# A change to a kernel

A Trainium2 kernel in raw Bass. Each change is traced through the code before it is run; then its result is given, and at the end why.

## The inputs

From the reference program:

~~~python
kernel_name = 'mk_dlrm_tower_d1_rec_r8_65f806'
~~~

The reference program's inputs, by name, type and shape:

~~~text
dense_ctx: float32 [512, 16]
ids: int32 [512, 8]
tbl_0: float32 [12500, 1024]
tbl_1: float32 [1250, 1024]
tbl_2: float32 [1000, 1024]
tbl_3: float32 [12500, 1024]
tbl_4: float32 [1000, 1024]
tbl_5: float32 [1250, 1024]
tbl_6: float32 [1250, 1024]
tbl_7: float32 [1250, 1024]
W_top1: float32 [1040, 512]
b_top1: float32 [512]
W_top2: float32 [512, 256]
b_top2: float32 [256]
W_top3: float32 [256, 1]
L0_rec_Wn1: float32 [1024, 1024]
L0_rec_bn1: float32 [1024]
L0_rec_Wn2: float32 [1024, 1024]
L0_rec_bn2: float32 [1024]
L0_rec_Wa1: float32 [2048, 1024]
L0_rec_ba1: float32 [1024]
L0_rec_Wa2: float32 [1024, 1024]
L0_rec_ba2: float32 [1024]
L0_rec_Wo1: float32 [2048, 1024]
L0_rec_bo1: float32 [1024]
L0_rec_Wo2: float32 [1024, 1024]
L0_rec_bo2: float32 [1024]
L0_rec_not_idx: int32 [2]
L0_rec_and_pairs: int32 [2, 2]
L0_rec_or_pairs: int32 [1, 2]
~~~

## The kernel

This version passes the check below. Parts that the changes do not touch are left out, as marked.

~~~python
from contextlib import ExitStack
import concourse.bass as bass
from concourse import mybir
P = 128
F32 = mybir.dt.float32
F32R = mybir.dt.float32r
I32 = mybir.dt.int32
ALU = mybir.AluOpType
ACT = mybir.ActivationFunctionType
AX = mybir.AxisListType
SCRATCH = 4096
N_NAT = 6
N_RAW = 4
N_SPLIT = 2
KG = 4
N_SLOTS = 8
def logic_tower(nc, dense, ids, fields, table, first_row, Wn1, Wn2, Wa1, Wa2, Wo1, Wo2, Wt1, Wt2, bias_rows, out):
    B, NF = ids.shape
    H = Wn1.shape[0]
    ND = dense.shape[1]
    T1, T2 = Wt1.shape[1], Wt2.shape[1]
    BT, KT = B // P, H // P
    M1, M2 = T1 // P, T2 // P
    N_BIAS = bias_rows.shape[0]
    assert B == 512 and KT == 2 * KG and M1 == KG and NF == 8 and ND <= P
    S_NOT1, S_NOT2, S_AND1, S_OR1, S_MIX, S_TOP1 = (n * KT for n in range(6))
    S_TOP2 = S_TOP1 + M1
    S_Y = S_TOP2 + M2
    G_NOT1, G_NOT2, G_AND1 = 0, 2 * KT, 4 * KT
    G_OR1, G_MIX, G_TOP1 = G_AND1 + 4 * KT, G_AND1 + 8 * KT, G_AND1 + 12 * KT
# ... lines 31 to 33 left out
    C_W3 = C_T2 + M2
    assert N_BIAS == C_W3 + M2
    U_REM = N_SLOTS * BT
    ring = [u % N_NAT for u in range(2 * BT)] + [u % BT for u in range(2 * BT)]
    ring += [(u + BT) % N_NAT for u in range(4 * BT)]
    nat_use = [ring[:u + 1].count(ring[u]) for u in range(U_REM)]
    nat_prior = [max((v for v in range(u) if ring[v] == ring[u]), default=None) for u in range(U_REM)]
    with ExitStack() as ctx:
        def sb(name, shape, dt):
            return ctx.enter_context(nc.sbuf_tensor(name, shape, dt))
        def sem(name):
            return ctx.enter_context(nc.semaphore(name))
# ... lines 46 to 49 left out
        nat = sb("nat", [P, N_NAT, H], F32)
        w_raw = sb("w_raw", [P, N_RAW, KG, P], F32)
        w_hi = sb("w_hi", [P, N_SPLIT, KG, P], F32R)
        w_lo = sb("w_lo", [P, N_SPLIT, KG, P], F32R)
        ident = sb("ident", [P, P], F32)
        bias = sb("bias", [P, N_BIAS], F32)
        mix_bias = sb("mix_bias", [P, KT], F32)
        rows_i = sb("rows_i", [P, BT, N_SLOTS], I32)
        field_rows_i = sb("field_rows_i", [P, BT, NF], I32)
        rem_e = sb("rem_e", [P, NF], F32)
        rem_t = sb("rem_t", [P, 2], F32)
        one_by_count = sb("one_by_count", [P, 1], F32)
        flags = sb("flags", [P, 2, N_SLOTS], I32)
        rem_rows = tanh_out[:, 0, :, :].rearrange("p k b -> p (k b)").rearrange("p (t h) -> p t h", t=BT)
        rem_sum = tanh_out[:, 1, :, :].rearrange("p k b -> p (k b)").rearrange("p (t h) -> p t h", t=BT)
        setup = and_hidden[:, :, :].rearrange("p k b -> p (k b)")
        used = [0]
        def scratch(n, dt=F32):
            at, used[0] = used[0], used[0] + n
            v = setup[:, at:at + n]
            return v if dt == F32 else v.bitcast(dt)
        ids_i = scratch(BT * NF, I32).rearrange("p (t f) -> p t f", t=BT)
        ids_f = scratch(BT * NF).rearrange("p (t f) -> p t f", t=BT)
# ... lines 73 to 75 left out
        first_f = scratch(NF)
        field_no_i = scratch(NF, I32)
        field_no = scratch(NF)
        is_field = scratch(N_SLOTS * NF).rearrange("p (s f) -> p s f", s=N_SLOTS)
        picked = scratch(BT * N_SLOTS * NF).rearrange("p (t s f) -> p t s f", t=BT, s=N_SLOTS)
        rows_f = scratch(BT * N_SLOTS).rearrange("p (t s) -> p t s", t=BT)
        is_not = scratch(3 * N_SLOTS).rearrange("p (a s) -> p a s", a=3)
        paired = scratch(NF)
        remains = scratch(NF)
# ... lines 85 to 91 left out
        TAIL_W, TAIL_X = KT - 2, KT - 1
        top_out = tanh_out[:, 1, 0:M2, :]
        y_row = tanh_out[0:1, 1, M2, :]
        mm = ctx.enter_context(nc.psum_tensor("mm", [P, 2, 2, B], F32))
        tp = ctx.enter_context(nc.psum_tensor("tp", [P, 2, KT, P], F32))
        rem_dram = nc.dram_tensor("rem_dram", [P, BT, H], F32, kind="Internal").ap()
        ids_in = sem("ids_in")
        fields_in = sem("fields_in")
        first_in = sem("first_in")
        bias_in = sem("bias_in")
        dense_in = sem("dense_in")
        dense_w_in = sem("dense_w_in")
        nat_in = [sem(f"nat_in{n}") for n in range(N_NAT)]
        rem_in = [sem(f"rem_in{n}") for n in range(BT)]
        raw_in = [sem(f"raw_in{n}") for n in range(N_RAW)]
        const_made = sem("const_made")
        setup_step = sem("setup_step")
        rows_ready = sem("rows_ready")
# ... lines 110 to 114 left out
        rem_back = sem("rem_back")
# ... lines 116 to 120 left out
        w_ready = sem("w_ready")
        w_used = sem("w_used")
        transposed = sem("transposed")
        fill_hi = sem("fill_hi")
        filled = sem("filled")
        pair_hi = sem("pair_hi")
        pair_lo = sem("pair_lo")
# ... lines 128 to 133 left out
        evacuated = sem("evacuated")
# ... lines 135 to 139 left out
        def _(sp):
            def granule(w, k_tile, m, g, q):
                if not (isinstance(g, int) and g < N_RAW):
                    sp.wait_ge(w_ready, g - N_RAW + 1)
                src = w[k_tile * P:(k_tile + KG) * P, bass.ds(m * P, P)].rearrange("(k p) n -> p k n", p=P)
                sp.dma_start(w_raw[:, q, :, :], src).then_inc(raw_in[q], 16)
            def two_steps(parts, g0, i):
                for n in range(2 * len(parts)):
                    half, part = divmod(n, len(parts))
                    w, k_tile = parts[part]
                    granule(w, k_tile, i * 2 + half, i * (2 * len(parts)) + (g0 + n), (g0 + n) % N_RAW)
            not1 = [(Wn1, 0), (Wn1, KG)]
            two_steps(not1, G_NOT1, 0)
            with sp.Fori(1, KT // 2) as i:
                two_steps(not1, G_NOT1, i)
            with sp.Fori(0, KT // 2) as i:
                two_steps([(Wn2, 0), (Wn2, KG)], G_NOT2, i)
            with sp.Fori(0, KT // 2) as i:
                two_steps([(Wa1, n * KG) for n in range(4)], G_AND1, i)
            with sp.Fori(0, KT // 2) as i:
                two_steps([(Wo1, n * KG) for n in range(4)], G_OR1, i)
            with sp.Fori(0, KT // 2) as i:
                two_steps([(Wa2, 0), (Wa2, KG), (Wo2, 0), (Wo2, KG)], G_MIX, i)
            with sp.Fori(0, M1 // 2) as i:
                two_steps([(Wt1, 0), (Wt1, KG)], G_TOP1, i)
            for m in range(M2):
                granule(Wt2, 0, m, G_TOP2 + m, (G_TOP2 + m) % N_RAW)
            sp.wait_ge(y_ready, 1)
            sp.dma_start(out.rearrange("b o -> o b"), y_row).then_inc(stored, 16)
            sp.wait_ge(stored, 16)
        @block.gpsimd
        def _(pool):
            pool.iota(field_no_i, pattern=[[1, NF]], base=0, channel_multiplier=0).then_inc(const_made, 1)
            pool.memset(ident[:, :], 0.0).then_inc(const_made, 1)
            pool.memset(rem_sum, 0.0).then_inc(const_made, 1)
            pool.wait_ge(const_made, 3)
            pool.affine_select(out=ident[:, :], in_=ident[:, :], compare_op=ALU.not_equal, fill=1.0, base=0,
                               pattern=[[-1, P]], channel_multiplier=1).then_inc(const_made, 1)
            def gather(u):
                slot, bt = divmod(u, BT)
                if nat_prior[u] is not None:
                    pool.wait_ge(transposed, nat_prior[u] + 1)
                pool.indirect_dma_start(
                    nat[:, ring[u], :], None, table,
                    bass.IndirectOffsetOnAxis(ap=rows_i[:, bt, slot:slot + 1], axis=0)
                ).then_inc(nat_in[ring[u]], 16)
            pool.wait_ge(rows_ready, 1)
            for u in range(2 * BT):
                gather(u)
            pool.wait_ge(rows_ready, 2)
            for f in range(NF):
                for bt in range(BT):
                    if f:
                        pool.wait_ge(rem_used, (f - 1) * BT + bt + 1)
                    pool.indirect_dma_start(
                        rem_rows[:, bt, :], None, table,
                        bass.IndirectOffsetOnAxis(ap=field_rows_i[:, bt, f:f + 1], axis=0)
                    ).then_inc(rem_in[bt], 16)
            pool.wait_ge(rem_used, NF * BT)
            pool.dma_start(rem_dram, rem_sum).then_inc(rem_stored, 16)
            for u in range(2 * BT, U_REM):
                gather(u)
            pool.wait_ge(transposed, U_REM)
            pool.wait_ge(rem_stored, 16)
            pool.dma_start(nat[:, 0:BT, :], rem_dram).then_inc(rem_back, 16)
            pool.memset(nat[:, BT:BT + 2, 0:B], 0.0).then_inc(tail_zeroed, 1)
            pool.wait_ge(tail_zeroed, 1)
            pool.dma_start(dense_nat[:, :, 0:ND], dense.rearrange("(t p) d -> p t d", p=P)).then_inc(dense_in, 16)
            pool.dma_start(dense_w[0:ND, :], Wt1[H:H + ND, :]).then_inc(dense_w_in, 16)
        @block.tensor
        def _(pe):
            def transpose_rows(u, i=0):
                if u < U_REM:
                    pe.wait_ge(nat_in[ring[u]], i * 16 + 16 * nat_use[u])
                    buf = ring[u]
                else:
                    pe.wait_ge(rem_back, 16)
                    buf = u - U_REM
                if u >= 2:
                    pe.wait_ge(filled, i * BT + (u - 1))
                for k in range(KT):
                    last = pe.transpose(tp[:, u % 2, k, :], nat[:, buf, k * P:(k + 1) * P], ident[:, :])
                last.then_inc(transposed, 1)
            def products(bank, wh, wl, x, k, first, last):
                for j, buf in enumerate(x):
                    pe.matmul(bank[:, j, :], wh, x_hi[:, buf, k, :], start=first, stop=False)
                    pe.matmul(bank[:, j, :], wh, x_lo[:, buf, k, :], start=False, stop=False)
                for j, buf in enumerate(x):
                    ins = pe.matmul(bank[:, j, :], wl, x_hi[:, buf, k, :], start=False, stop=last)
                return ins
            def step(t, g, parity, operands, before=None, after=None, q0=0, dense_m=None):
                bank = mm[:, parity, :, :]
                pe.wait_ge(evacuated, t - 1) if not (isinstance(t, int) and t < 2) else None
                if dense_m is not None:
                    pe.wait_ge(tail_ready, 2)
                    cols = slice(dense_m * P, (dense_m + 1) * P)
                    products(bank, x_hi[:, 1, TAIL_W, cols], x_lo[:, 1, TAIL_W, cols], (1,), TAIL_X, True, False)
                n = sum(size for _, size in operands)
                tiles = [(x, k) for x, size in operands for k in range(size)]
                for at, (x, k) in enumerate(tiles):
                    if at % KG == 0:
                        pe.wait_ge(w_ready, g + at // KG + 1)
                    if before and at in before:
                        pe.wait_ge(*before[at])
                    q = (q0 + at // KG) % N_SPLIT
                    ins = products(bank, w_hi[:, q, at % KG, :], w_lo[:, q, at % KG, :], x, k,
                                   at == 0 and dense_m is None, at == n - 1)
                    if at % KG == KG - 1:
                        ins.then_inc(w_used, 1)
                    if after and at in after:
                        transpose_rows(after[at])
            def stage(t0, g0, operands, first, last, before=None):
                granules = sum(size for _, size in operands) // KG
                with pe.Fori(first, last) as i:
                    for half in range(2):
                        step(i * 2 + (t0 + half), i * (2 * granules) + (g0 + half * granules), half, operands, before)
            pe.wait_ge(bias_in, 16)
            pe.wait_ge(const_made, 4)
            pe.transpose(mm[:, 0, 0, 0:N_BIAS], bias_raw[0:N_BIAS, :], ident[0:N_BIAS, 0:N_BIAS]).then_inc(bias_turned, 1)
            for u in range(BT):
                transpose_rows(u)
            pe.wait_ge(bias_ready, 1)
            for x in range(2):
                pe.wait_ge(filled, (x + 1) * BT)
                for k in range(KT):
                    q, kk = divmod(k, KG)
                    pe.wait_ge(w_ready, q + 1)
                    ins = products(mm[:, 0, x:x + 1, :], w_hi[:, q, kk, :], w_lo[:, q, kk, :], (x,), k,
                                   k == 0, k == KT - 1)
                    if x == 1 and kk == KG - 1:
                        ins.then_inc(w_used, 1)
                    if x == 0 and k % 2 == 0:
                        transpose_rows(BT + k // 2)
            nots = [((0, 1), KT)]
            step(1, G_NOT1 + 2, 1, nots)
            stage(S_NOT1, G_NOT1, nots, 1, KT // 2)
            with pe.Fori(0, 2) as i:
                for n in range(BT):
                    step(i * BT + (S_NOT2 + n), i * (2 * BT) + (G_NOT2 + 2 * n), n % 2, [((2, 3), KT)],
                         {KT - 1: (evacuated, S_NOT2)})
                    transpose_rows(2 * BT + n, i)
            pairs = [((0, 1), KT), ((2, 3), KT)]
            before = {k: (pair_lo, 2 * k + 2) for k in range(KT)} | {KT: (filled, 6 * BT)}
            step(S_AND1, G_AND1, 0, pairs, before, after={k: 4 * BT + k for k in range(KT)})
            step(S_AND1 + 1, G_AND1 + 4, 1, pairs)
            stage(S_AND1, G_AND1, pairs, 1, KT // 2 - 1)
            step(S_OR1 - 2, G_OR1 - 8, 0, pairs)
            step(S_OR1 - 1, G_OR1 - 4, 1, pairs, after={KT + k: 6 * BT + k for k in range(KT)})
            stage(S_OR1, G_OR1, [((0,), KT), ((1,), KT)], 0, KT // 2,
                  {0: (filled, 7 * BT), KT: (filled, 8 * BT)})
            mixed = [((2,), KT), ((3,), KT)]
            before = {KT - 1: (and_ready, KT), 2 * KT - 1: (evacuated, S_MIX)}
            step(S_MIX, G_MIX, 0, mixed, before, after={KT + 2 * n: U_REM + n for n in range(BT)})
            pe.wait_ge(dense_in, 16)
            pe.wait_ge(filled, U_REM + BT - 1)
            for bt in range(BT):
                last = pe.transpose(tp[:, 0, bt, :], dense_nat[:, bt, :], ident[:, :])
            last.then_inc(tail_turned, 1)
            step(S_MIX + 1, G_MIX + 4, 1, mixed, before)
            stage(S_MIX, G_MIX, mixed, 1, KT // 2, before)
# ... lines 300 to 308 left out
        def column(c, m):
            return bias[:, bass.ds(m + c, 1)]
        def tile(t, m):
            return t[:, bass.ds(m, 1), :].rearrange("p k b -> p (k b)")
        @block.scalar
        def _(act):
            act.dma_start(ids_i, ids.rearrange("(t p) f -> p t f", p=P)).then_inc(ids_in, 16)
            act.dma_start(fields_i, fields.partition_broadcast(P)).then_inc(fields_in, 16)
            act.dma_start(first_i, first_row.partition_broadcast(P)).then_inc(first_in, 16)
            act.dma_start(bias_raw[0:N_BIAS, :], bias_rows).then_inc(bias_in, 16)
            def split(c, i=0, per=0):
                g = i * per + c
                act.wait_ge(raw_in[c % N_RAW], i * (16 * (per // N_RAW)) + 16 * (c // N_RAW + 1))
                if c >= N_SPLIT:
                    act.wait_ge(w_used, g - N_SPLIT + 1)
                act.activation(w_hi[:, c % N_SPLIT, :, :], w_raw[:, c % N_RAW, :, :], ACT.Copy).then_inc(w_hi_ready, 1)
            def fill(u, buf):
                slot, bt = divmod(u, BT)
                to = x_hi[:, buf, :, bt * P:(bt + 1) * P]
                act.wait_ge(transposed, u + 1)
                if slot < 2:
                    act.activation(to, tp[:, u % 2, :, :], ACT.Copy).then_inc(fill_hi, 1)
                    return
                if slot < 4:
                    with act.If(is_not_field[slot] == 0):
                        act.activation(to, tp[:, u % 2, :, :], ACT.Copy).then_inc(fill_hi, 1)
                    with act.Else():
                        act.sem_inc(fill_hi, 1)
                    return
                with act.If(is_not_field[slot] == 0):
                    act.activation(to, tp[:, u % 2, :, :], ACT.Copy).then_inc(fill_hi, 1)
                with act.Else():
                    of = tanh_out[:, bass.ds(which_not[slot], 1), :, bt * P:(bt + 1) * P]
                    act.activation(to, of.rearrange("p a k b -> p (a k) b"), ACT.Copy).then_inc(fill_hi, 1)
            def to_hidden(bufs, c):
                def evac(m, t, parity):
                    n = len(bufs)
                    for j in range(n):
# ... lines 347 to 354 left out
            def not2_evac(m, t, parity):
                act.wait_ge(rem_stored, 16)
                for j in range(2):
                    last = act.activation(tile(tanh_out[:, j, :, :], m), mm[:, parity, j, :], ACT.Tanh,
                                          bias=column(C_N2, m))
                last.then_inc(evac_act, 1)
                act.wait_ge(evac_act, t + 1)
                for buf in range(2):
                    with act.If(is_not_field[2 + buf] == 1):
                        of = tanh_out[:, bass.ds(which_not[2 + buf], 1), m, :]
                        act.activation(x_hi[:, buf, m, :], of.rearrange("p a b -> p (a b)"), ACT.Copy).then_inc(pair_hi, 1)
                    with act.Else():
                        act.sem_inc(pair_hi, 1)
            def and_evac(m, t, parity):
                act.activation(tile(and_hidden, m), mm[:, parity, 0, :], ACT.Relu, bias=column(C_A1, m))
                act.activation(mm[:, parity, 1, :], mm[:, parity, 1, :], ACT.Relu,
                               bias=column(C_A1, m)).then_inc(evac_act, 1)
            def or_evac(m, t, parity):
                act.activation(tile(x_hi[:, 2, :, :], m), tile(and_hidden, m), ACT.Copy).then_inc(and_hi, 1)
                to_hidden((3,), C_O1)(m, t, parity)
# ... lines 375 to 378 left out
            def step(i, half, t0, g0, granules, evac):
                per = 2 * granules
                c = g0 + half * granules
                for n in range(2, granules + 2):
                    split(c + n, i, per)
                act.wait_ge(w_used, i * per + c + granules)
                evac(i * 2 + half, i * 2 + (t0 + half), half)
            def stage(t0, g0, granules, evac, first=0, last=KT // 2):
                with act.Fori(first, last) as i:
                    for half in range(2):
                        step(i, half, t0, g0, granules, evac)
# ... lines 390 to 398 left out
            for m in range(KT):
                c = G_NOT2 + 2 * m
                split(c + 2)
                split(c + 3)
                act.wait_ge(w_used, c + 2)
                not2_evac(m, S_NOT2 + m, m % 2)
                fill(2 * BT + m, m // BT)
            for u in range(4 * BT, 5 * BT):
                fill(u, 2)
            split(G_AND1 + 2)
            for u in range(5 * BT, 6 * BT):
                fill(u, 3)
            for n in range(3, 6):
                split(G_AND1 + n)
            act.wait_ge(w_used, G_AND1 + 4)
            and_evac(0, S_AND1, 0)
            step(0, 1, S_AND1, G_AND1, 4, and_evac)
            stage(S_AND1, G_AND1, 4, and_evac, 1, KT // 2 - 1)
            step(KT // 2 - 1, 0, S_AND1, G_AND1, 4, and_evac)
            split(G_OR1 - 2)
            split(G_OR1 - 1)
            act.wait_ge(w_used, G_OR1 - 2)
            for u in range(6 * BT, 7 * BT):
                fill(u, 0)
# ... lines 423 to 449 left out
        def _(dve):
            done = [0]
            def link(ins):
                done[0] += 1
                ins.then_inc(setup_step, 1)
                dve.wait_ge(setup_step, done[0])
            dve.wait_ge(fields_in, 16)
            dve.wait_ge(const_made, 3)
            dve.tensor_copy(fields_f, fields_i).then_inc(setup_step, 1)
            dve.tensor_copy(field_no, field_no_i).then_inc(setup_step, 1)
            dve.wait_ge(ids_in, 16)
            dve.wait_ge(first_in, 16)
            dve.tensor_copy(ids_f, ids_i).then_inc(setup_step, 1)
            done[0] = 3
            link(dve.tensor_copy(first_f, first_i))
            dve.tensor_tensor(ids_f, ids_f, first_f.unsqueeze(1).to_broadcast([P, BT, NF]), ALU.add).then_inc(setup_step, 1)
            done[0] = 5
            link(dve.tensor_tensor(is_field, fields_f.unsqueeze(2).to_broadcast([P, N_SLOTS, NF]),
                                   field_no.unsqueeze(1).to_broadcast([P, N_SLOTS, NF]), ALU.is_equal))
            for bt in range(BT):
                last = dve.tensor_tensor(picked[:, bt, :, :], is_field,
                                         ids_f[:, bt, :].unsqueeze(1).to_broadcast([P, N_SLOTS, NF]), ALU.mult)
            link(last)
            link(dve.tensor_reduce(rows_f, picked, AX.X, ALU.add))
            dve.tensor_copy(rows_i[:, :, :], rows_f).then_inc(rows_ready, 1)
            dve.tensor_copy(field_rows_i[:, :, :], ids_f).then_inc(rows_ready, 1)
            link(dve.tensor_reduce(paired, is_field[:, 2:N_SLOTS, :].rearrange("p s f -> p f s"), AX.X, ALU.max))
            link(dve.tensor_scalar(remains, paired, -1.0, 1.0, ALU.mult, ALU.add))
            link(dve.tensor_reduce(other[:, 0:1], remains, AX.X, ALU.add))
            link(dve.tensor_scalar(other[:, 0:1], other[:, 0:1], float((N_SLOTS - 2) // 2), None, ALU.add))
            dve.reciprocal(one_by_count[:, :], other[:, 0:1]).then_inc(setup_step, 1)
            done[0] += 1
            link(dve.tensor_tensor(no_not, is_field[:, 0, :], is_field[:, 1, :], ALU.max))
# ... lines 483 to 500 left out
            dve.scalar_tensor_tensor(mix_bias[:, :], bias[:, C_A2:C_A2 + KT], 2.0, bias[:, C_O2:C_O2 + KT],
                                     ALU.mult, ALU.add).then_inc(bias_ready, 1)
            def split(c, i=0, per=0):
                dve.wait_ge(w_hi_ready, i * per + c + 1)
                dve.tensor_tensor(w_lo[:, c % N_SPLIT, :, :], w_raw[:, c % N_RAW, :, :],
                                  w_hi[:, c % N_SPLIT, :, :].bitcast(F32), ALU.subtract).then_inc(w_ready, 1)
            def fill(u, buf):
                slot, bt = divmod(u, BT)
                cols = slice(bt * P, (bt + 1) * P)
                to, hi = x_lo[:, buf, :, cols], x_hi[:, buf, :, cols].bitcast(F32)
                dve.wait_ge(fill_hi, u + 1)
                if slot < 2:
                    dve.tensor_tensor(to, tp[:, u % 2, :, :], hi, ALU.subtract).then_inc(filled, 1)
                    return
                if slot < 4:
                    with dve.If(is_not_field[slot] == 0):
                        dve.tensor_tensor(to, tp[:, u % 2, :, :], hi, ALU.subtract).then_inc(filled, 1)
                    with dve.Else():
                        dve.sem_inc(filled, 1)
                    return
                with dve.If(is_not_field[slot] == 0):
                    dve.tensor_tensor(to, tp[:, u % 2, :, :], hi, ALU.subtract).then_inc(filled, 1)
                with dve.Else():
                    of = tanh_out[:, bass.ds(which_not[slot], 1), :, cols].rearrange("p a k b -> p (a k) b")
                    dve.tensor_tensor(to, of, hi, ALU.subtract).then_inc(filled, 1)
            def lo_part(buf, m, src):
                return dve.tensor_tensor(tile(x_lo[:, buf, :, :], m), src,
                                         tile(x_hi[:, buf, :, :], m).bitcast(F32), ALU.subtract)
            def to_hidden(bufs):
                def evac(m, t, parity):
                    dve.wait_ge(evac_act, t + 1)
                    for j, buf in enumerate(bufs):
                        last = lo_part(buf, m, mm[:, parity, j, :])
                    last.then_inc(evacuated, 1)
                return evac
            def not2_evac(m, t, parity):
                dve.wait_ge(evac_act, t + 1)
                dve.sem_inc(evacuated, 1)
                for buf in range(2):
                    dve.wait_ge(pair_hi, 2 * m + buf + 1)
                    with dve.If(is_not_field[2 + buf] == 1):
                        of = tanh_out[:, bass.ds(which_not[2 + buf], 1), m, :]
                        dve.tensor_tensor(x_lo[:, buf, m, :], of.rearrange("p a b -> p (a b)"),
                                          x_hi[:, buf, m, :].bitcast(F32), ALU.subtract).then_inc(pair_lo, 1)
                    with dve.Else():
                        dve.sem_inc(pair_lo, 1)
            def and_evac(m, t, parity):
                dve.wait_ge(evac_act, t + 1)
                dve.tensor_tensor(tile(and_hidden, m), tile(and_hidden, m), mm[:, parity, 1, :],
                                  ALU.add).then_inc(evacuated, 1)
# ... lines 551 to 567 left out
            def mix_used(m):
                return m * 4 + (G_MIX + 4)
            def step(i, half, t0, g0, granules, evac):
                per = 2 * granules
                c = g0 + half * granules
                for n in range(2, granules + 2):
                    split(c + n, i, per)
                evac(i * 2 + half, i * 2 + (t0 + half), half)
            def stage(t0, g0, granules, evac, first=0, last=KT // 2):
                with dve.Fori(first, last) as i:
                    for half in range(2):
                        step(i, half, t0, g0, granules, evac)
            def not1_evac(m, t, parity):
# ... lines 581 to 583 left out
                for bt in range(BT):
                    dve.wait_ge(rem_in[bt], m * 16 + 16)
                    dve.scalar_tensor_tensor(rem_sum[:, bt, :], rem_rows[:, bt, :], rem_e[:, bass.ds(m, 1)],
                                             rem_sum[:, bt, :], ALU.mult, ALU.add).then_inc(rem_used, 1)
            split(0)
            split(1)
# ... lines 590 to 593 left out
            stage(S_NOT1, G_NOT1, 2, not1_evac, 1)
            is_not_field = {s: dve.value_load(flags[0:1, 0, s:s + 1], min_val=0, max_val=1) for s in range(2, N_SLOTS)}
            which_not = {s: dve.value_load(flags[0:1, 1, s:s + 1], min_val=0, max_val=1) for s in range(2, N_SLOTS)}
            for m in range(KT):
                split(G_NOT2 + 2 * m + 2)
                split(G_NOT2 + 2 * m + 3)
                not2_evac(m, S_NOT2 + m, m % 2)
                fill(2 * BT + m, m // BT)
            for u in range(4 * BT, 5 * BT):
                fill(u, 2)
            split(G_AND1 + 2)
            for u in range(5 * BT, 6 * BT):
                fill(u, 3)
            for n in range(3, 6):
                split(G_AND1 + n)
            and_evac(0, S_AND1, 0)
            step(0, 1, S_AND1, G_AND1, 4, and_evac)
            stage(S_AND1, G_AND1, 4, and_evac, 1, KT // 2 - 1)
            step(KT // 2 - 1, 0, S_AND1, G_AND1, 4, and_evac)
            split(G_OR1 - 2)
            split(G_OR1 - 1)
            for u in range(6 * BT, 7 * BT):
                fill(u, 0)
            split(G_OR1)
            for u in range(7 * BT, 8 * BT):
                fill(u, 1)
            split(G_OR1 + 1)
            and_evac(KT - 1, S_OR1 - 1, 1)
            dve.wait_ge(evacuated, S_OR1)
            stage(S_OR1, G_OR1, 4, or_evac)
            split(G_MIX + 2)
            split(G_MIX + 3)
            dve.wait_ge(evacuated, S_MIX)
            for bt in range(BT):
                u = U_REM + bt
                part = tanh_out[:, 0, :, bt * P:(bt + 1) * P]
                dve.wait_ge(transposed, u + 1)
                dve.tensor_tensor(part, part, tp[:, u % 2, :, :], ALU.add).then_inc(filled, 1)
            split(G_MIX + 4)
            split(G_MIX + 5)
            dve.wait_ge(filled, U_REM + BT)
            mix_evac(0, S_MIX, 0)
            dve.wait_ge(tail_hi, 1)
            dve.tensor_tensor(x_lo[:, 1, TAIL_X, :], tp[:, 0, 0:BT, :].rearrange("p t b -> p (t b)"),
                              x_hi[:, 1, TAIL_X, :].bitcast(F32), ALU.subtract).then_inc(tail_ready, 1)
            dve.wait_ge(tail_hi, 2)
            dve.tensor_tensor(x_lo[:, 1, TAIL_W, :], dense_w, x_hi[:, 1, TAIL_W, :].bitcast(F32),
# ... lines 641 to 648 left out
def kernel(dense_ctx, ids, tbl_0, tbl_1, tbl_2, tbl_3, tbl_4, tbl_5, tbl_6, tbl_7, W_top1, b_top1, W_top2, b_top2,
# ... lines 650 to 653 left out
    from concourse.bass_utils import run_bass_kernel_spmd
    tables = [tbl_0, tbl_1, tbl_2, tbl_3, tbl_4, tbl_5, tbl_6, tbl_7]
    sizes = [t.shape[0] for t in tables]
    arrays = {
        "dense": dense_ctx,
        "ids": ids,
        "fields": np.concatenate([np.ravel(L0_rec_not_idx), np.ravel(np.transpose(L0_rec_and_pairs)),
                                  np.ravel(L0_rec_or_pairs)]),
        "table": np.concatenate(tables),
        "first_row": np.array([sum(sizes[:n]) for n in range(len(sizes))], np.int32),
        "Wn1": L0_rec_Wn1, "Wn2": L0_rec_Wn2, "Wa1": L0_rec_Wa1, "Wa2": L0_rec_Wa2,
        "Wo1": L0_rec_Wo1, "Wo2": L0_rec_Wo2, "Wt1": W_top1, "Wt2": W_top2,
# ... lines 666 to 670 left out
    aps = {k: nc.dram_tensor(k, v.shape, mybir.dt.from_np(v.dtype), kind="ExternalInput").ap()
           for k, v in arrays.items()}
    out = nc.dram_tensor("out", (ids.shape[0], 1), F32, kind="ExternalOutput").ap()
# ... lines 674 to 676 left out
~~~

## The check

Each version is built for the chip and then run in the instruction-level simulator with its race detector on. The run must end, and the outputs must be finite and agree with the reference within bounds. A version can fail by a data race, a semaphore race, a deadlock, NaN or inf, wrong values, a read of memory that it has not written, or a refusal by the build. The simulator fills memory that was never written with NaN and refuses most reads of bytes that still belong to an earlier tile.

## Change 1, to the kernel above

~~~diff
--- before.py
+++ after.py
@@ -14,6 +14,9 @@
 N_SPLIT = 2
 KG = 4
 N_SLOTS = 8
+N_TURNED = 6
+Q = 4
+R = P // Q
 def logic_tower(nc, dense, ids, fields, table, first_row, Wn1, Wn2, Wa1, Wa2, Wo1, Wo2, Wt1, Wt2, bias_rows, out):
     B, NF = ids.shape
     H = Wn1.shape[0]
@@ -34,10 +37,8 @@
     C_W3 = C_T2 + M2
     assert N_BIAS == C_W3 + M2
     U_REM = N_SLOTS * BT
-    ring = [u % N_NAT for u in range(2 * BT)] + [u % BT for u in range(2 * BT)]
-    ring += [(u + BT) % N_NAT for u in range(4 * BT)]
-    nat_use = [ring[:u + 1].count(ring[u]) for u in range(U_REM)]
-    nat_prior = [max((v for v in range(u) if ring[v] == ring[u]), default=None) for u in range(U_REM)]
+    U_PAIR = 2 * BT
+    X_USES = [sum(u % N_NAT == n for u in range(U_PAIR)) for n in range(N_NAT)]
     with ExitStack() as ctx:
         def sb(name, shape, dt):
             return ctx.enter_context(nc.sbuf_tensor(name, shape, dt))
@@ -54,7 +55,8 @@
         ident = sb("ident", [P, P], F32)
         bias = sb("bias", [P, N_BIAS], F32)
         mix_bias = sb("mix_bias", [P, KT], F32)
-        rows_i = sb("rows_i", [P, BT, N_SLOTS], I32)
+        rows_i = sb("rows_i", [P, BT, 2], I32)
+        quarter_rows = sb("quarter_rows", [P, BT * Q, N_SLOTS - 2], I32)
         field_rows_i = sb("field_rows_i", [P, BT, NF], I32)
         rem_e = sb("rem_e", [P, NF], F32)
         rem_t = sb("rem_t", [P, 2], F32)
@@ -77,8 +79,13 @@
         field_no_i = scratch(NF, I32)
         field_no = scratch(NF)
         is_field = scratch(N_SLOTS * NF).rearrange("p (s f) -> p s f", s=N_SLOTS)
-        picked = scratch(BT * N_SLOTS * NF).rearrange("p (t s f) -> p t s f", t=BT, s=N_SLOTS)
-        rows_f = scratch(BT * N_SLOTS).rearrange("p (t s) -> p t s", t=BT)
+        picked = scratch(BT * 2 * NF).rearrange("p (t s f) -> p t s f", t=BT, s=2)
+        rows_f = scratch(BT * 2).rearrange("p (t s) -> p t s", t=BT)
+        quadrant = scratch(1)
+        q_ids_i = scratch(BT * Q * NF, I32).rearrange("p (t f) -> p t f", f=NF)
+        q_ids_f = scratch(BT * Q * NF).rearrange("p (t f) -> p t f", f=NF)
+        q_picked = scratch(BT * Q * (N_SLOTS - 2) * NF).rearrange("p (t s f) -> p t s f", f=NF, s=N_SLOTS - 2)
+        q_rows_f = scratch(BT * Q * (N_SLOTS - 2)).rearrange("p (t s) -> p t s", s=N_SLOTS - 2)
         is_not = scratch(3 * N_SLOTS).rearrange("p (a s) -> p a s", a=3)
         paired = scratch(NF)
         remains = scratch(NF)
@@ -94,10 +101,21 @@
         y_row = tanh_out[0:1, 1, M2, :]
         mm = ctx.enter_context(nc.psum_tensor("mm", [P, 2, 2, B], F32))
         tp = ctx.enter_context(nc.psum_tensor("tp", [P, 2, KT, P], F32))
+        quarters = table.rearrange("r (i c) -> (r i) c", i=Q)
+        def raw_buf(u):
+            return u % 2
+        def turned_buf(u):
+            n = (u - U_PAIR) % N_TURNED
+            if n >= N_TURNED - 2:
+                return tp[:, n - (N_TURNED - 2), :, :]
+            return nat[:, 2 + n, :].rearrange("p (k b) -> p k b", k=KT)
+        def by_quarter(rows):
+            return rows.rearrange("p (i k c) -> p k i c", i=Q, k=KT)
         rem_dram = nc.dram_tensor("rem_dram", [P, BT, H], F32, kind="Internal").ap()
         ids_in = sem("ids_in")
         fields_in = sem("fields_in")
         first_in = sem("first_in")
+        q_ids_in = sem("q_ids_in")
         bias_in = sem("bias_in")
         dense_in = sem("dense_in")
         dense_w_in = sem("dense_w_in")
@@ -121,6 +139,7 @@
         w_ready = sem("w_ready")
         w_used = sem("w_used")
         transposed = sem("transposed")
+        turned = sem("turned")
         fill_hi = sem("fill_hi")
         filled = sem("filled")
         pair_hi = sem("pair_hi")
@@ -154,7 +173,9 @@
                 two_steps(not1, G_NOT1, i)
             with sp.Fori(0, KT // 2) as i:
                 two_steps([(Wn2, 0), (Wn2, KG)], G_NOT2, i)
-            with sp.Fori(0, KT // 2) as i:
+            for n in range(8):
+                granule(Wa1, (n // 4 * 2 + n % 2) * KG, n // 2 % 2, G_AND1 + n, (G_AND1 + n) % N_RAW)
+            with sp.Fori(1, KT // 2) as i:
                 two_steps([(Wa1, n * KG) for n in range(4)], G_AND1, i)
             with sp.Fori(0, KT // 2) as i:
                 two_steps([(Wo1, n * KG) for n in range(4)], G_OR1, i)
@@ -175,31 +196,41 @@
             pool.wait_ge(const_made, 3)
             pool.affine_select(out=ident[:, :], in_=ident[:, :], compare_op=ALU.not_equal, fill=1.0, base=0,
                                pattern=[[-1, P]], channel_multiplier=1).then_inc(const_made, 1)
-            def gather(u):
+            for i in range(Q):
+                pool.memset(quadrant[i * R:(i + 1) * R, :], float(i)).then_inc(const_made, 1)
+            def gather(rows, tab, index, signal):
+                pool.indirect_dma_start(rows, None, tab,
+                                        bass.IndirectOffsetOnAxis(ap=index, axis=0)).then_inc(signal, 16)
+            def gather_quarters(u):
                 slot, bt = divmod(u, BT)
-                if nat_prior[u] is not None:
-                    pool.wait_ge(transposed, nat_prior[u] + 1)
-                pool.indirect_dma_start(
-                    nat[:, ring[u], :], None, table,
-                    bass.IndirectOffsetOnAxis(ap=rows_i[:, bt, slot:slot + 1], axis=0)
-                ).then_inc(nat_in[ring[u]], 16)
+                if u < U_PAIR + 2:
+                    pool.wait_ge(transposed, U_PAIR)
+                else:
+                    pool.wait_ge(turned, u - U_PAIR - 1)
+                for g in range(Q):
+                    n = bt * Q + g
+                    gather(nat[:, raw_buf(u), g * (H // Q):(g + 1) * (H // Q)], quarters,
+                           quarter_rows[:, n, slot - 2:slot - 1], nat_in[raw_buf(u)])
             pool.wait_ge(rows_ready, 1)
-            for u in range(2 * BT):
-                gather(u)
-            pool.wait_ge(rows_ready, 2)
+            for u in range(U_PAIR):
+                slot, bt = divmod(u, BT)
+                if u >= N_NAT:
+                    pool.wait_ge(transposed, u - N_NAT + 1)
+                gather(nat[:, u % N_NAT, :], table, rows_i[:, bt, slot:slot + 1], nat_in[u % N_NAT])
+            pool.wait_ge(rows_ready, 3)
             for f in range(NF):
                 for bt in range(BT):
                     if f:
                         pool.wait_ge(rem_used, (f - 1) * BT + bt + 1)
-                    pool.indirect_dma_start(
-                        rem_rows[:, bt, :], None, table,
-                        bass.IndirectOffsetOnAxis(ap=field_rows_i[:, bt, f:f + 1], axis=0)
-                    ).then_inc(rem_in[bt], 16)
+                    gather(rem_rows[:, bt, :], table, field_rows_i[:, bt, f:f + 1], rem_in[bt])
+                if f == 0:
+                    gather_quarters(U_PAIR)
+                    gather_quarters(U_PAIR + 1)
             pool.wait_ge(rem_used, NF * BT)
             pool.dma_start(rem_dram, rem_sum).then_inc(rem_stored, 16)
-            for u in range(2 * BT, U_REM):
-                gather(u)
-            pool.wait_ge(transposed, U_REM)
+            for u in range(U_PAIR + 2, U_REM):
+                gather_quarters(u)
+            pool.wait_ge(filled, U_REM)
             pool.wait_ge(rem_stored, 16)
             pool.dma_start(nat[:, 0:BT, :], rem_dram).then_inc(rem_back, 16)
             pool.memset(nat[:, BT:BT + 2, 0:B], 0.0).then_inc(tail_zeroed, 1)
@@ -208,18 +239,19 @@
             pool.dma_start(dense_w[0:ND, :], Wt1[H:H + ND, :]).then_inc(dense_w_in, 16)
         @block.tensor
         def _(pe):
-            def transpose_rows(u, i=0):
-                if u < U_REM:
-                    pe.wait_ge(nat_in[ring[u]], i * 16 + 16 * nat_use[u])
-                    buf = ring[u]
-                else:
-                    pe.wait_ge(rem_back, 16)
-                    buf = u - U_REM
+            def transpose_rows(rows, n):
+                for k in range(KT):
+                    last = pe.transpose(tp[:, n % 2, k, :], by_quarter(rows)[:, k, :, :], ident[:, :])
+                last.then_inc(transposed, 1)
+            def transpose_not(u):
+                pe.wait_ge(nat_in[u % N_NAT], 16 * (u // N_NAT + 1))
                 if u >= 2:
-                    pe.wait_ge(filled, i * BT + (u - 1))
-                for k in range(KT):
-                    last = pe.transpose(tp[:, u % 2, k, :], nat[:, buf, k * P:(k + 1) * P], ident[:, :])
-                last.then_inc(transposed, 1)
+                    pe.wait_ge(filled, u - 1)
+                transpose_rows(nat[:, u % N_NAT, :], u)
+            def transpose_rem(bt):
+                pe.wait_ge(rem_back, 16)
+                pe.wait_ge(filled, U_REM + max(bt - 1, 0))
+                transpose_rows(nat[:, bt, :], bt)
             def products(bank, wh, wl, x, k, first, last):
                 for j, buf in enumerate(x):
                     pe.matmul(bank[:, j, :], wh, x_hi[:, buf, k, :], start=first, stop=False)
@@ -247,7 +279,7 @@
                     if at % KG == KG - 1:
                         ins.then_inc(w_used, 1)
                     if after and at in after:
-                        transpose_rows(after[at])
+                        transpose_rem(after[at])
             def stage(t0, g0, operands, first, last, before=None):
                 granules = sum(size for _, size in operands) // KG
                 with pe.Fori(first, last) as i:
@@ -257,7 +289,7 @@
             pe.wait_ge(const_made, 4)
             pe.transpose(mm[:, 0, 0, 0:N_BIAS], bias_raw[0:N_BIAS, :], ident[0:N_BIAS, 0:N_BIAS]).then_inc(bias_turned, 1)
             for u in range(BT):
-                transpose_rows(u)
+                transpose_not(u)
             pe.wait_ge(bias_ready, 1)
             for x in range(2):
                 pe.wait_ge(filled, (x + 1) * BT)
@@ -269,27 +301,31 @@
                     if x == 1 and kk == KG - 1:
                         ins.then_inc(w_used, 1)
                     if x == 0 and k % 2 == 0:
-                        transpose_rows(BT + k // 2)
+                        transpose_not(BT + k // 2)
             nots = [((0, 1), KT)]
             step(1, G_NOT1 + 2, 1, nots)
             stage(S_NOT1, G_NOT1, nots, 1, KT // 2)
-            with pe.Fori(0, 2) as i:
-                for n in range(BT):
-                    step(i * BT + (S_NOT2 + n), i * (2 * BT) + (G_NOT2 + 2 * n), n % 2, [((2, 3), KT)],
-                         {KT - 1: (evacuated, S_NOT2)})
-                    transpose_rows(2 * BT + n, i)
-            pairs = [((0, 1), KT), ((2, 3), KT)]
-            before = {k: (pair_lo, 2 * k + 2) for k in range(KT)} | {KT: (filled, 6 * BT)}
-            step(S_AND1, G_AND1, 0, pairs, before, after={k: 4 * BT + k for k in range(KT)})
-            step(S_AND1 + 1, G_AND1 + 4, 1, pairs)
-            stage(S_AND1, G_AND1, pairs, 1, KT // 2 - 1)
-            step(S_OR1 - 2, G_OR1 - 8, 0, pairs)
-            step(S_OR1 - 1, G_OR1 - 4, 1, pairs, after={KT + k: 6 * BT + k for k in range(KT)})
+            stage(S_NOT2, G_NOT2, [((2, 3), KT)], 0, KT // 2, {KT - 1: (evacuated, S_NOT2)})
+            for n in range(4):
+                half, parity = divmod(n, 2)
+                if half == 0:
+                    pe.wait_ge(evacuated, S_AND1 + parity - 1)
+                elif parity == 0:
+                    pe.wait_ge(filled, U_PAIR + 4 * BT)
+                for k in range(KT):
+                    g, kk = G_AND1 + 2 * n + k // KG, k % KG
+                    pe.wait_ge(w_ready, g + 1) if kk == 0 else None
+                    pe.wait_ge(pair_lo, 2 * k + 2) if n == 0 else None
+                    ins = products(mm[:, parity, :, :], w_hi[:, g % N_SPLIT, kk, :], w_lo[:, g % N_SPLIT, kk, :],
+                                   (2 * half, 2 * half + 1), k, half == 0 and k == 0, half == 1 and k == KT - 1)
+                    if kk == KG - 1:
+                        ins.then_inc(w_used, 1)
+            stage(S_AND1, G_AND1, [((0, 1), KT), ((2, 3), KT)], 1, KT // 2)
             stage(S_OR1, G_OR1, [((0,), KT), ((1,), KT)], 0, KT // 2,
-                  {0: (filled, 7 * BT), KT: (filled, 8 * BT)})
+                  {0: (filled, U_REM - BT), KT: (filled, U_REM)})
             mixed = [((2,), KT), ((3,), KT)]
             before = {KT - 1: (and_ready, KT), 2 * KT - 1: (evacuated, S_MIX)}
-            step(S_MIX, G_MIX, 0, mixed, before, after={KT + 2 * n: U_REM + n for n in range(BT)})
+            step(S_MIX, G_MIX, 0, mixed, before, after={KT + 2 * n: n for n in range(BT)})
             pe.wait_ge(dense_in, 16)
             pe.wait_ge(filled, U_REM + BT - 1)
             for bt in range(BT):
@@ -316,6 +352,9 @@
             act.dma_start(fields_i, fields.partition_broadcast(P)).then_inc(fields_in, 16)
             act.dma_start(first_i, first_row.partition_broadcast(P)).then_inc(first_in, 16)
             act.dma_start(bias_raw[0:N_BIAS, :], bias_rows).then_inc(bias_in, 16)
+            for i in range(Q):
+                act.dma_start(q_ids_i[i * R:(i + 1) * R, :, :],
+                              ids.rearrange("(t r) f -> r t f", r=R)).then_inc(q_ids_in, 16)
             def split(c, i=0, per=0):
                 g = i * per + c
                 act.wait_ge(raw_in[c % N_RAW], i * (16 * (per // N_RAW)) + 16 * (c // N_RAW + 1))
@@ -325,18 +364,19 @@
             def fill(u, buf):
                 slot, bt = divmod(u, BT)
                 to = x_hi[:, buf, :, bt * P:(bt + 1) * P]
-                act.wait_ge(transposed, u + 1)
                 if slot < 2:
+                    act.wait_ge(transposed, u + 1)
                     act.activation(to, tp[:, u % 2, :, :], ACT.Copy).then_inc(fill_hi, 1)
                     return
+                act.wait_ge(turned, u - U_PAIR + 1)
                 if slot < 4:
                     with act.If(is_not_field[slot] == 0):
-                        act.activation(to, tp[:, u % 2, :, :], ACT.Copy).then_inc(fill_hi, 1)
+                        act.activation(to, turned_buf(u), ACT.Copy).then_inc(fill_hi, 1)
                     with act.Else():
                         act.sem_inc(fill_hi, 1)
                     return
                 with act.If(is_not_field[slot] == 0):
-                    act.activation(to, tp[:, u % 2, :, :], ACT.Copy).then_inc(fill_hi, 1)
+                    act.activation(to, turned_buf(u), ACT.Copy).then_inc(fill_hi, 1)
                 with act.Else():
                     of = tanh_out[:, bass.ds(which_not[slot], 1), :, bt * P:(bt + 1) * P]
                     act.activation(to, of.rearrange("p a k b -> p (a k) b"), ACT.Copy).then_inc(fill_hi, 1)
@@ -402,17 +442,21 @@
                 split(c + 3)
                 act.wait_ge(w_used, c + 2)
                 not2_evac(m, S_NOT2 + m, m % 2)
-                fill(2 * BT + m, m // BT)
-            for u in range(4 * BT, 5 * BT):
-                fill(u, 2)
+                for u in range(U_PAIR + 2 * m, U_PAIR + 2 * m + 2) if m < BT else ():
+                    fill(u, u // BT - 2)
+            fill(16, 2), fill(17, 2), fill(18, 2), fill(19, 2)
             split(G_AND1 + 2)
-            for u in range(5 * BT, 6 * BT):
-                fill(u, 3)
-            for n in range(3, 6):
+            fill(20, 3), fill(21, 3)
+            split(G_AND1 + 3)
+            fill(22, 3), fill(23, 3)
+            for n in range(4, 7):
                 split(G_AND1 + n)
-            act.wait_ge(w_used, G_AND1 + 4)
+            act.wait_ge(w_used, G_AND1 + 6)
             and_evac(0, S_AND1, 0)
-            step(0, 1, S_AND1, G_AND1, 4, and_evac)
+            for n in range(7, 10):
+                split(G_AND1 + n)
+            act.wait_ge(w_used, G_AND1 + 8)
+            and_evac(1, S_AND1 + 1, 1)
             stage(S_AND1, G_AND1, 4, and_evac, 1, KT // 2 - 1)
             step(KT // 2 - 1, 0, S_AND1, G_AND1, 4, and_evac)
             split(G_OR1 - 2)
@@ -466,13 +510,21 @@
             done[0] = 5
             link(dve.tensor_tensor(is_field, fields_f.unsqueeze(2).to_broadcast([P, N_SLOTS, NF]),
                                    field_no.unsqueeze(1).to_broadcast([P, N_SLOTS, NF]), ALU.is_equal))
-            for bt in range(BT):
-                last = dve.tensor_tensor(picked[:, bt, :, :], is_field,
-                                         ids_f[:, bt, :].unsqueeze(1).to_broadcast([P, N_SLOTS, NF]), ALU.mult)
-            link(last)
+            link(dve.tensor_tensor(picked, is_field[:, 0:2, :].unsqueeze(1).to_broadcast([P, BT, 2, NF]),
+                                   ids_f.unsqueeze(2).to_broadcast([P, BT, 2, NF]), ALU.mult))
             link(dve.tensor_reduce(rows_f, picked, AX.X, ALU.add))
             dve.tensor_copy(rows_i[:, :, :], rows_f).then_inc(rows_ready, 1)
             dve.tensor_copy(field_rows_i[:, :, :], ids_f).then_inc(rows_ready, 1)
+            NS = N_SLOTS - 2
+            dve.wait_ge(q_ids_in, 16 * Q)
+            dve.wait_ge(const_made, 4 + Q)
+            link(dve.tensor_copy(q_ids_f, q_ids_i))
+            link(dve.tensor_tensor(q_ids_f, q_ids_f, first_f.unsqueeze(1).to_broadcast([P, BT * Q, NF]), ALU.add))
+            link(dve.tensor_tensor(q_picked, is_field[:, 2:N_SLOTS, :].unsqueeze(1).to_broadcast([P, BT * Q, NS, NF]),
+                                   q_ids_f.unsqueeze(2).to_broadcast([P, BT * Q, NS, NF]), ALU.mult))
+            link(dve.tensor_reduce(q_rows_f, q_picked, AX.X, ALU.add))
+            dve.tensor_scalar(quarter_rows[:, :, :], q_rows_f, float(Q), quadrant[:, 0:1], ALU.mult,
+                              ALU.add).then_inc(rows_ready, 1)
             link(dve.tensor_reduce(paired, is_field[:, 2:N_SLOTS, :].rearrange("p s f -> p f s"), AX.X, ALU.max))
             link(dve.tensor_scalar(remains, paired, -1.0, 1.0, ALU.mult, ALU.add))
             link(dve.tensor_reduce(other[:, 0:1], remains, AX.X, ALU.add))
@@ -504,6 +556,13 @@
                 dve.wait_ge(w_hi_ready, i * per + c + 1)
                 dve.tensor_tensor(w_lo[:, c % N_SPLIT, :, :], w_raw[:, c % N_RAW, :, :],
                                   w_hi[:, c % N_SPLIT, :, :].bitcast(F32), ALU.subtract).then_inc(w_ready, 1)
+            def turn(u):
+                n = u - U_PAIR
+                dve.wait_ge(nat_in[raw_buf(u)], 16 * X_USES[raw_buf(u)] + 16 * Q * (n // 2 + 1))
+                if n >= N_TURNED:
+                    dve.wait_ge(filled, u - N_TURNED + 1)
+                dve.transpose(turned_buf(u).rearrange("p k (g r) -> p g k r", g=Q),
+                              nat[:, raw_buf(u), :].rearrange("p (g k c) -> p g k c", g=Q, k=KT)).then_inc(turned, 1)
             def fill(u, buf):
                 slot, bt = divmod(u, BT)
                 cols = slice(bt * P, (bt + 1) * P)
@@ -514,12 +573,12 @@
                     return
                 if slot < 4:
                     with dve.If(is_not_field[slot] == 0):
-                        dve.tensor_tensor(to, tp[:, u % 2, :, :], hi, ALU.subtract).then_inc(filled, 1)
+                        dve.tensor_tensor(to, turned_buf(u), hi, ALU.subtract).then_inc(filled, 1)
                     with dve.Else():
                         dve.sem_inc(filled, 1)
                     return
                 with dve.If(is_not_field[slot] == 0):
-                    dve.tensor_tensor(to, tp[:, u % 2, :, :], hi, ALU.subtract).then_inc(filled, 1)
+                    dve.tensor_tensor(to, turned_buf(u), hi, ALU.subtract).then_inc(filled, 1)
                 with dve.Else():
                     of = tanh_out[:, bass.ds(which_not[slot], 1), :, cols].rearrange("p a k b -> p (a k) b")
                     dve.tensor_tensor(to, of, hi, ALU.subtract).then_inc(filled, 1)
@@ -594,28 +653,41 @@
             stage(S_NOT1, G_NOT1, 2, not1_evac, 1)
             is_not_field = {s: dve.value_load(flags[0:1, 0, s:s + 1], min_val=0, max_val=1) for s in range(2, N_SLOTS)}
             which_not = {s: dve.value_load(flags[0:1, 1, s:s + 1], min_val=0, max_val=1) for s in range(2, N_SLOTS)}
+            turn_at = [(8, 9), (10, 11), (12, 13), (14, 15), (16, 17), (18, 19), (20,), (21,)]
             for m in range(KT):
                 split(G_NOT2 + 2 * m + 2)
                 split(G_NOT2 + 2 * m + 3)
                 not2_evac(m, S_NOT2 + m, m % 2)
-                fill(2 * BT + m, m // BT)
-            for u in range(4 * BT, 5 * BT):
-                fill(u, 2)
+                for u in turn_at[m]:
+                    turn(u)
+                for u in range(U_PAIR + 2 * m, U_PAIR + 2 * m + 2) if m < BT else ():
+                    fill(u, u // BT - 2)
+            fill(16, 2), fill(17, 2)
+            turn(22)
+            fill(18, 2), fill(19, 2)
             split(G_AND1 + 2)
-            for u in range(5 * BT, 6 * BT):
-                fill(u, 3)
-            for n in range(3, 6):
+            turn(23)
+            fill(20, 3), fill(21, 3)
+            split(G_AND1 + 3)
+            fill(22, 3), fill(23, 3)
+            for n in range(4, 7):
                 split(G_AND1 + n)
             and_evac(0, S_AND1, 0)
-            step(0, 1, S_AND1, G_AND1, 4, and_evac)
-            stage(S_AND1, G_AND1, 4, and_evac, 1, KT // 2 - 1)
-            step(KT // 2 - 1, 0, S_AND1, G_AND1, 4, and_evac)
+            for n in range(7, 10):
+                split(G_AND1 + n)
+            and_evac(1, S_AND1 + 1, 1)
+            turn(24)
+            for m in range(2, KT - 1):
+                step(m // 2, m % 2, S_AND1, G_AND1, 4, and_evac)
+                turn(23 + m)
             split(G_OR1 - 2)
             split(G_OR1 - 1)
-            for u in range(6 * BT, 7 * BT):
-                fill(u, 0)
+            fill(24, 0), fill(25, 0)
+            turn(30)
+            fill(26, 0), fill(27, 0)
             split(G_OR1)
-            for u in range(7 * BT, 8 * BT):
+            turn(31)
+            for u in range(28, 32):
                 fill(u, 1)
             split(G_OR1 + 1)
             and_evac(KT - 1, S_OR1 - 1, 1)
@@ -625,10 +697,9 @@
             split(G_MIX + 3)
             dve.wait_ge(evacuated, S_MIX)
             for bt in range(BT):
-                u = U_REM + bt
                 part = tanh_out[:, 0, :, bt * P:(bt + 1) * P]
-                dve.wait_ge(transposed, u + 1)
-                dve.tensor_tensor(part, part, tp[:, u % 2, :, :], ALU.add).then_inc(filled, 1)
+                dve.wait_ge(transposed, U_PAIR + bt + 1)
+                dve.tensor_tensor(part, part, tp[:, bt % 2, :, :], ALU.add).then_inc(filled, 1)
             split(G_MIX + 4)
             split(G_MIX + 5)
             dve.wait_ge(filled, U_REM + BT)
@@ -654,12 +725,13 @@
     from concourse.bass_utils import run_bass_kernel_spmd
     tables = [tbl_0, tbl_1, tbl_2, tbl_3, tbl_4, tbl_5, tbl_6, tbl_7]
     sizes = [t.shape[0] for t in tables]
+    H_TILES = tbl_0.shape[1] // P
     arrays = {
         "dense": dense_ctx,
         "ids": ids,
         "fields": np.concatenate([np.ravel(L0_rec_not_idx), np.ravel(np.transpose(L0_rec_and_pairs)),
                                   np.ravel(L0_rec_or_pairs)]),
-        "table": np.concatenate(tables),
+        "table": np.concatenate(tables).reshape(-1, H_TILES, Q, R).transpose(0, 2, 1, 3).reshape(-1, H_TILES * P),
         "first_row": np.array([sum(sizes[:n]) for n in range(len(sizes))], np.int32),
         "Wn1": L0_rec_Wn1, "Wn2": L0_rec_Wn2, "Wa1": L0_rec_Wa1, "Wa2": L0_rec_Wa2,
         "Wo1": L0_rec_Wo1, "Wo2": L0_rec_Wo2, "Wt1": W_top1, "Wt2": W_top2,
~~~

### Trace

1. Diff in order.
 - Constants `N_TURNED`, `Q = 4`, `R = 32`; `ring`, `nat_use` and `nat_prior` go; `U_PAIR = 8` and `X_USES` come.
 - `rows_i` shrinks; `quarter_rows` [P,16,6] is new; new scratch pieces are cut from `setup`.
 - `quarters`, `raw_buf`, `turned_buf` (nat 2..5, both halves of tp) and `by_quarter`; semaphores `q_ids_in`, `turned`.
 - SP: first eight Wa1 granules reordered.
 - Pool: quadrant memsets, quarter gathers, final wait on `filled`.
 - PE: of the table rows only NOT rows and the remainder are transposed there; AND steps 0 and 1 split into halves.
 - ACT: `q_ids_i` DMAs; fills read `turned_buf`.
 - DVE: quarter-index arithmetic, `turn`, new orders.
 - Host: table columns permuted.

2. Layout. The host turns each row from (k, i, c) to (i, k, c), so quarter i holds features `k*128 + 32i + c`. `q_ids_i` partition 32i+r, entry t, holds ids row 32t+r. `quarter_rows` is `row*4 + quadrant`, and `quarters` makes DRAM row 4*row+i. Gather g of tile bt thus puts batch row 32g+r of the tile, quarter i, on partition 32i+r at columns 256g..256g+255. The VectorE transpose works in 32×32 blocks (the Trainium skill, VectorE page), giving partition 32i+c, element r. The output view `"p k (g r) -> p g k r"` stores it at k, 32g+r. That is exactly feature k*128+partition, batch 32g+r. Both APs are [P,4,8,32] fp32, three free dims. The PSUM write is 4-byte, so the PSUM page's write-dtype rule is kept.

3. Remainder layout: are permuted sums turned right? Rows come whole from the permuted table, the sum is elementwise, and `by_quarter(rows)[:, k, :, :]` reads 32 elements at stride 256 in order i, c: feature k*128+32i+c. NOT rows use the same view. The operand is [P,4,32] against an output [P,128]: 128 elements, partition from dim 0. The Trainium skill does not say that such a free pattern is forbidden; the builder's shape check remains a small unknown.

4. Setup. Scratch additions: 1+128+128+768+96, less the shrinkage of picked and rows; the visible total is under 2000 of the 4096 columns. `quadrant` memsets start at 0, 32, 64, 96. Could PE's `wait_ge(const_made, 4)` be met by a memset before `affine_select`? All come from Pool after value 3; each Q7 core works in order and an instruction completes when all eight finish, so the fourth increment is `affine_select`'s. DVE waits `4 + Q` = 8 and `q_ids_in` 64, all four DMAs in full. The new chain is linked; `first_f` and `is_field` were linked earlier. Pool waits `rows_ready, 3` before any quarter index is read. `q_picked` has three free dims on its widest operand.

5. Gather ring. `X_USES` for buffers 0 and 1 is 2 each (u=0,6 and 1,7). `gather_quarters(8)` waits `transposed, 8`, so all six nat rows are free. turn(8) waits nat_in[0] ≥ 32+64=96. gather(10) waits turned ≥ 1; gather(31) waits 22, which is turn(29), the earlier owner of buffer 1. turn(30), n=22, waits 32+64*12=800; buffer 0 has exactly 12 quarter sets. Every wait is for the full count, so in-flight DMAs cannot fill each other's sums.

6. Does Pool block in the middle of the remainder? After f=0 it needs transposed 8. PE reaches transpose_not(7) in the first NOT product; that needs filled ≥ 6. Part of DVE's startup is left out (`not1_evac` too), but evacuation 0 needs only `rem_in` at 16, already issued before this wait. Evacuation 1 needs f=1 and follows PE's later step. No cycle shows.

7. Turned ring. turn(u) for n≥6 waits filled ≥ u-5. turn(14) needs 9: fills 8 and 9 stand in m=0. turn(18) needs 13, turn(20) needs 15, turn(21) needs 16: fill(15) is in m=3. turn(22) needs 17, after fill(16). turn(23) needs 18, after 19. turn(24) needs 19; turn(29) needs 24, all of fills 8..23 are done. turn(30) needs 25 after fill(24); turn(31) needs 26 after fill(25). ACT's reads are covered because DVE's fill waits `fill_hi`.

8. PSUM. turn(12) writes tp half 0, turn(13) half 1, each two banks. PE's last earlier write is u=7; DVE fills 6 and 7 waited for ACT's reads. ACT fill(12) waits turned ≥ 5 while DVE writes half 1 in turn(13): different banks. DVE's fill(12) starts after ACT's. In the mix step transpose_rem(0) and (1) wait filled ≥ 32, (2) waits 33, (3) waits 34: each half was read by then. The dense transposes wait 35, the count of rem 2's add. `transposed` values 9..12 match `U_PAIR + bt + 1`.

9. AND beginning. PE n=0 and n=1 wait evacuated 15 and 16, freeing parities 0 and 1. Are fills 8..15 of x 0,1 finished? w_ready ≥ 33 comes from split(32), a DVE engine instruction after fill(15) in a FIFO, so yes. `pair_lo` covers the NOT columns. n=2 waits filled 24, all of x 2,3. Granules: n=0:32,33 n=1:34,35 n=2:36,37 n=3:38,39; SP loads k tiles 0,4 m0; 0,4 m1; 8,12 m0; 8,12 m1: a match. The two accumulations open together are in different banks, so one `start` does not clear the other's bits.

10. Deadlock by slots: split(34) needs w_used 33, available from n=0 without fills. split(36) needs 35, from n=1. split(37) needs 36, also n=1; split(38) needs 37, from n=2, which needs fill 23, placed before split(36) on both engines. and_evac(0) waits w_used 38, and_evac(1) 40. split(41) needs 40, from n=3, which waits for no evacuation. PE t=18 needs evacuated 17, from and_evac(0).

11. x 2,3 overwrite: ACT fill(16) follows `wait_ge(w_used, 32)` at m=7, so NOT2 has finished reading. turn(16)..turn(21) stand in m=4..7, so ACT and DVE do not wait crosswise. DVE m=2..6 issue turns 25..29 and splits 42..61, meeting ACT's stage plus step. Fill 24 follows w_used 62; OR waits filled 28 and 32, equal to the old 7*BT and 8*BT.

12. Tail: Pool overwrites nat after filled ≥ 32, so every turned buffer has been read; raw buffers 0 and 1 were read by turns 30 and 31, which precede those fills. `rem_stored` orders the DRAM round trip.

13. Weighing: no fault found. The riskiest new access is the VectorE write into tp in turn(12)/turn(18)/turn(30), closed by `dve.wait_ge(filled, u - N_TURNED + 1)` and by the fill order for the first trip. What remains is builder acceptance of the multi-dimensional transpose operands and left-out lines. The forecast is a pass.

Verdict before the run: it passes the check (chance of passing: 76 in 100).

### Result

The version was refused by the build.

~~~text
AssertionError: matmul: the stationary operand (lhsT) lowers to [[6144, 128], [256, 4], [1, 32]], which must be a [K, M] pattern with exactly one free dimension (got 3 dims including the partition dim); slice or rearrange lhsT so its free dims merge (the compiler back end: "RHS AP can only have one free dimension")
  line 240, in logic_tower: @block.tensor
  line 292, in _: transpose_not(u)
  line 250, in transpose_not: transpose_rows(nat[:, u % N_NAT, :], u)
  line 244, in transpose_rows: last = pe.transpose(tp[:, n % 2, k, :], by_quarter(rows)[:, k, :, :], ident[:, :])
~~~

## Trying a fix

The first line of the message names the stationary operand of a transpose: `[[6144, 128], [256, 4], [1, 32]]`, so two free dimensions where one is allowed. 6144 is `N_NAT` * H. The change made the host order each row (i, k, c), so `by_quarter(rows)[:, k, :, :]` takes 4 runs of 32 at step 256, which cannot merge. `transpose_rem` would hit it too. One repair is to make each k tile one stride while keeping quarters contiguous. Row order (i, c, k) does both: feature k*128 + 32i + c sits at column 8*(32i + c) + k, so a k tile is 128 elements at step 8. The `turn` input must follow. Splitting each PE transpose by quarter would also give one free dimension, with four times the instructions.

~~~diff
--- before.py
+++ after.py
@@ -111,5 +111,5 @@
             return nat[:, 2 + n, :].rearrange("p (k b) -> p k b", k=KT)
         def by_quarter(rows):
-            return rows.rearrange("p (i k c) -> p k i c", i=Q, k=KT)
+            return rows.rearrange("p (j k) -> p k j", k=KT)
         rem_dram = nc.dram_tensor("rem_dram", [P, BT, H], F32, kind="Internal").ap()
         ids_in = sem("ids_in")
@@ -242,5 +242,5 @@
             def transpose_rows(rows, n):
                 for k in range(KT):
-                    last = pe.transpose(tp[:, n % 2, k, :], by_quarter(rows)[:, k, :, :], ident[:, :])
+                    last = pe.transpose(tp[:, n % 2, k, :], by_quarter(rows)[:, k, :], ident[:, :])
                 last.then_inc(transposed, 1)
             def transpose_not(u):
@@ -562,6 +562,5 @@
                 if n >= N_TURNED:
                     dve.wait_ge(filled, u - N_TURNED + 1)
-                dve.transpose(turned_buf(u).rearrange("p k (g r) -> p g k r", g=Q),
-                              nat[:, raw_buf(u), :].rearrange("p (g k c) -> p g k c", g=Q, k=KT)).then_inc(turned, 1)
+                dve.transpose(turned_buf(u), by_quarter(nat[:, raw_buf(u), :])).then_inc(turned, 1)
             def fill(u, buf):
                 slot, bt = divmod(u, BT)
@@ -732,5 +731,5 @@
         "fields": np.concatenate([np.ravel(L0_rec_not_idx), np.ravel(np.transpose(L0_rec_and_pairs)),
                                   np.ravel(L0_rec_or_pairs)]),
-        "table": np.concatenate(tables).reshape(-1, H_TILES, Q, R).transpose(0, 2, 1, 3).reshape(-1, H_TILES * P),
+        "table": np.concatenate(tables).reshape(-1, H_TILES, Q, R).transpose(0, 2, 3, 1).reshape(-1, H_TILES * P),
         "first_row": np.array([sum(sizes[:n]) for n in range(len(sizes))], np.int32),
         "Wn1": L0_rec_Wn1, "Wn2": L0_rec_Wn2, "Wa1": L0_rec_Wa1, "Wa2": L0_rec_Wa2,
~~~

The stationary operand becomes 128 elements at step 8, one free dimension, for NOT rows and remainder alike. In `turn`, block (k, g) reads columns 256g + 8c + k and writes k, 32g + r on partition 32i + c, as before. No wait, count or buffer changes. The new risk is the builder's view of a [P, 8, 128] VectorE transpose with a strided input. A second fault hidden behind the build refusal is the other risk. A pass is more likely than not. Chance of passing: 66 in 100.

The patched version failed with a data race.

~~~text
RaceCondition: Serialization hazard (Pool instruction with Q7 core 2 writing SBUF partitions 32-47 then Pool instruction with Q7 core 0 writing SBUF partitions 32-47): the earlier instruction is Pool instruction #9 and engine Pool is only synchronized with Pool instructions through #8 when the current instruction issues; two Q7 cores both reading, or both writing, the same 16 SBUF partitions at the same time can corrupt data and hang the Pool engine (seen on trn2 hardware). Make the Pool engine wait for the earlier instruction's completion before it issues the current one.
Earlier instruction:
I-433 :  PL TensorScalarAffineSelect out=[dt.float32@ident_set:[[128, 128], [1, 128]]] in=[R[Pool_val_1065353216_434], dt.float32@ident_set:[[128, 128], [1, 128]]] base=0 pattern=[[-1, 128]] channel_multiplier=1 compare_op=AluOpType.not_equal fill_value=nan  update:S[const_made]++1
[cut]
~~~

### A second try, on top of the first

The run shows the first fault gone: the version builds. A second fault, hidden behind the refusal, now shows. The message's earlier instruction is Pool instruction #9, the `affine_select` on `ident`; the current one is cut off. Its core 0 on partitions 32-47 fits the change's `quadrant` memset for i = 1: Q7 cores count from the operand's start partition, 32, while `affine_select`, from 0, puts core 2 there. Pool has waited only for `const_made` 3, through #8. Memsets i = 2 and 3 meet it too, at 64 and 96. One wait for `const_made` 4 before the loop supplies its completion. The four memsets use cores 0 and 1 on disjoint partitions. The next Pool memset, on `nat`, follows `rows_ready` 3, which DVE signals after `const_made` 4 + `Q`.

~~~diff
--- before.py
+++ after.py
@@ -197,4 +197,5 @@
             pool.affine_select(out=ident[:, :], in_=ident[:, :], compare_op=ALU.not_equal, fill=1.0, base=0,
                                pattern=[[-1, P]], channel_multiplier=1).then_inc(const_made, 1)
+            pool.wait_ge(const_made, 4)
             for i in range(Q):
                 pool.memset(quadrant[i * R:(i + 1) * R, :], float(i)).then_inc(const_made, 1)
~~~

At the new wait only four increments have been issued, so 4 means that `affine_select` is complete, and Pool waits for nothing but itself: no deadlock. The memset increments now come after that wait, which also keeps PE's wait for 4 sound. No buffer or count changes. The remaining risk is a later fault that this early race hid, in the gathers, the turned ring or the values of the strided VectorE transpose. A pass remains somewhat more likely than not. Chance of passing: 66 in 100.

The patched version passed the check.

The passing run confirms both cures for the check; the patched version was not run on a chip. The first run had already shown the strided layout accepted by the build. No run tried the new wait without the layout edits. The wait gives up only the overlap of `affine_select` with the `quadrant` memsets. The printed code shows no other place to mend.

## Why change 1 failed

Two free pairs of more than one element each merge only if the outer step equals the inner step times the inner count, which here would be 32. The message itself states the limit of one free dimension for the stationary operand. Before the change `k * P:(k + 1) * P` kept it.

The second rule: two Q7 cores must not both read, or both write, the same 16 partitions in two Pool compute instructions without a wait by Pool for the earlier one's completion, or an explicit drain of Pool, before the later one. Cores are counted from the operand's start partition, so order in one queue is not enough. Before the change the printed Pool compute operands all started at partition 0.

On a chip. The build refuses this version, so no program exists and nothing reaches a chip.

The trace in hindsight. Step 3 went wrong. It wrote down the deciding facts, "32 elements at stride 256" and "The operand is [P,4,32] against an output [P,128]", then took the absence of a known prohibition as near enough to permission and left the shape check as "a small unknown". It counted elements and checked the partition dimension, but never asked whether the free dimensions merge. The stationary operands `w_hi[:, q, at % KG, :]` and `bias_raw[0:N_BIAS, :]` have one free dimension each, and the change made the only one in the printed code with two.

Step 4 missed the second fault. It listed the memset starts 0, 32, 64, 96 and asked only in what order the increments of `const_made` arrive, not which core serves which partitions in Pool instructions with no wait between them. The two that meet here, `affine_select` and the memset for i = 1, are not even adjacent: the memset for i = 0 stands between them.

Step 13 did keep builder acceptance as a risk, but of "multi-dimensional transpose operands" in general, and named the VectorE write into `tp` as the riskiest access. The waits recounted in steps 5 to 12 stand unchanged in the patched version, which passed.

To carry over. When a data layout is permuted and the TensorE transpose then reads it through a `rearrange`, lower the stationary operand to its [step, count] pairs and check that the free pairs merge into one: for pairs of more than one element, the outer step must equal the inner step times the inner count. When an operand of a Pool compute instruction starts at another partition than an operand of any earlier Pool compute instruction whose completion Pool has not waited for, count the Q7 cores from each start. Where two different cores would both read, or both write, the same 16 partitions, have Pool wait for the earlier instruction's completion.
